# A change to a kernel

A Trainium2 kernel in raw Bass. Each change is traced through the code before it is run; then its result is given, and at the end why.

## The kernel

This version passes the check below.

~~~python
from contextlib import ExitStack
import concourse.bass as bass
from concourse import mybir
F32 = mybir.dt.float32
BF16 = mybir.dt.bfloat16
F16 = mybir.dt.float16
I32 = mybir.dt.int32
ALU = mybir.AluOpType
ACT = mybir.ActivationFunctionType
AX = mybir.AxisListType
P = 128
B = 1024
T = B // P
S = 16
D = 16
Q = S * D
F = 39
K = 16
H = D
R = 8
GF = P // (2 * R)
G = -(-F // GF)
W = GF * R
HI = 2 * GF
HP = H // 2
N1, N2 = 512, 256
M1, M2 = N1 // P, N2 // P
DC = 16
EPAD = Q + 2 * R
GA = 3
FIELDS_A = 10
LP = 125
LMAX = 10
T2 = T // 2
HB = T2 * P
def window_grid():
    width = S * K
    grid = []
    for g in range(G):
        fields = range(g * GF, min((g + 1) * GF, F))
        bounds = [(max(0, (width * i + width - 1) // F - R + 1), width * i // F) for i in fields]
        fits = [(q0, step) for q0 in range(bounds[0][0], bounds[0][1] + 1) for step in (6, 7)
                if all(lo <= q0 + 13 * (n // 2) + step * (n % 2) <= hi for n, (lo, hi) in enumerate(bounds))]
        grid.append(fits[0])
    return grid
GRID = window_grid()
assert GRID[GA][0] >= FIELDS_A * D - R and GRID[GA - 1][0] + 13 * 3 + 7 + R <= FIELDS_A * D
def small_tables(rows):
    return [(f, n // LP) for f, n in enumerate(rows) if n % LP == 0 and n <= LP * LMAX]
def tower(nc, ids, small_ids, tables, tab_small, x0, w_top1_z, w_top1_d, w_top2, dense_t, params, meets, consts,
          small, out):
    NS = len(small)
    AT = [sum(j for f, j in small[:n]) for n in range(NS + 1)]
    SLOTS = AT[NS]
    large = [f for f in range(S) if f not in [f for f, j in small]]
    large_a = [f for f in large if f < FIELDS_A]
    large_b = [f for f in large if f >= FIELDS_A]
    late = [[n for n in (2 * t, 2 * t + 1) if n < NS] for t in range(3)]
    assert sum(len(n) for n in late) == NS
    with ExitStack() as ctx:
        def sb(name, shape, dt=F32):
            return ctx.enter_context(nc.sbuf_tensor(name, shape, dt))
        def psum(name, shape, dt=F32):
            return ctx.enter_context(nc.psum_tensor(name, shape, dt))
        def sem(name):
            return ctx.enter_context(nc.semaphore(name))
        ids_sb = sb("ids_sb", [P, T, S], I32)
        cst = sb("cst", [P, P + K + 2 + SLOTS])
        ident = cst[:, 0:P]
        same_k = cst[:, P:P + K]
        of_h = cst[:, P + K:P + K + 2]
        slot_row = cst[:, P + K + 2:]
        meets_sb = sb("meets_sb", [P, G, D, W], BF16)
        params_sb = sb("params_sb", [P, G * K + 2 * H + 2 + M1 + 2 * M2])
        alpha_sb = params_sb[:, 0:G * K].rearrange("p (g k) -> p g k", k=K)
        w_sb = params_sb[:, G * K:G * K + 2 * H].rearrange("p (q h) -> p q h", h=H)
        hv_sb = params_sb[:, G * K + 2 * H:G * K + 2 * H + 2]
        b1_sb = params_sb[:, G * K + 2 * H + 2:][:, 0:M1]
        b2_sb = params_sb[:, G * K + 2 * H + 2 + M1:][:, 0:M2]
        w3_sb = params_sb[:, G * K + 2 * H + 2 + M1 + M2:]
        alpha_pad = sb("alpha_pad", [P, G, 3, 2 * P - K], BF16)
        alpha3 = alpha_pad[:, :, :, P - K:P]
        alpha_r = sb("alpha_r", [P, 2, G, K])
        wbd = sb("wbd", [P, 2, H, K])
        a1t_sb = sb("a1t_sb", [P, 2, 2, P])
        coef = sb("coef", [P, G, HP, 2, K])
        w1_sb = sb("w1_sb", [P, 2, N1])
        w1d_sb = sb("w1d_sb", [DC, N1])
        w2_sb = sb("w2_sb", [P, M1, N2])
        dense_sb = sb("dense_sb", [DC, B])
        tab_sb = sb("tab_sb", [LP, SLOTS, D])
        tab3 = sb("tab3", [LP, SLOTS, 3, D], BF16)
        tab_r = sb("tab_r", [LP, SLOTS, D])
        ids_bc = sb("ids_bc", [LP, NS, B], F16)
        onehot = sb("onehot", [LP, SLOTS, HB], BF16)
        x_rep = sb("x_rep", [P, 2, G, HP, P])
        e_sb = sb("e_sb", [P, T, EPAD])
        e_both = sb("e_both", [P, 2, G, R, 2, GF])
        early = sb("early", [P, max(G * HP * P, NS * B)])
        x_sb = early[:, 0:G * HP * P].rearrange("p (g c b) -> p g c b", g=G, c=HP)
        ids_wide = early[0:LP, 0:NS * B].bitcast(I32).rearrange("p (a n b) -> p a n b", a=2, n=NS)
        z_sb = sb("z_sb", [P, 2, 2, P])
        h1_sb = sb("h1_sb", [P, M1, P])
        h2_sb = sb("h2_sb", [P, M2, P])
        y_sb = sb("y_sb", [P, T])
        ea = [psum(f"ea{i}", [P, 4, P]) for i in range(2)]
        eb = [psum(f"eb{i}", [P, 4, P]) for i in range(2)]
        hp1 = [psum(f"hp1_{i}", [P, 4, P]) for i in range(2)]
        zp = psum("zp", [P, 4, P])
        hp2 = psum("hp2", [P, 4, P])
        h2_ps, y_ps = hp2[:, 0:M2, :], hp2[:, M2, 0:1]
        s_ids = sem("s_ids")
        s_cst = sem("s_cst")
        s_params = sem("s_params")
        s_meets = [sem(f"s_meets_{i}") for i in range(3)]
        s_small_ids = [sem(f"s_small_ids_{i}") for i in range(4)]
        s_tab = sem("s_tab")
        s_w1 = sem("s_w1")
        s_w2 = sem("s_w2")
        s_xa = [sem("s_xa_0"), sem("s_xa_1")]
        s_xb = [sem("s_xb_0"), sem("s_xb_1")]
        s_ea = [sem("s_ea_0"), sem("s_ea_1")]
        s_eb = [sem("s_eb_0"), sem("s_eb_1")]
        e_pad = sem("e_pad")
        ids_cast = sem("ids_cast")
        tab_step = sem("tab_step")
        tab_ready = sem("tab_ready")
        oh_ready = sem("oh_ready")
        oh_done = sem("oh_done")
        oh_taken = sem("oh_taken")
        split_step = sem("split_step")
        alpha_split = sem("alpha_split")
        wbd_ready = sem("wbd_ready")
        pad_ready = sem("pad_ready")
        a1t_done = sem("a1t_done")
        a1t_copied = sem("a1t_copied")
        coef_done = sem("coef_done")
        coef_ready = sem("coef_ready")
        wina_ready = sem("wina_ready")
        winb_ready = sem("winb_ready")
        eta_done = sem("eta_done")
        etb_done = sem("etb_done")
        x_ready = sem("x_ready")
        z_done = sem("z_done")
        z_ready = sem("z_ready")
        h1_done = sem("h1_done")
        h1_ready = sem("h1_ready")
        h2_done = sem("h2_done")
        h2_ready = sem("h2_ready")
        y_done = sem("y_done")
        y_ready = sem("y_ready")
        s_out = sem("s_out")
        def flat(bank):
            return bank.rearrange("p a b -> p (a b)")
        def a1t_bank(g):
            return [zp, hp2][g % 2][:, 0:2, 0:W]
        def coef_bank(g):
            return flat(ea[g % 2][:, 0:2, :])
        def oh_bank(half, n):
            bank = [eb, hp1][half][n % 2]
            return flat(bank[:])[:, 0:T2 * 3 * D].rearrange("p (t s d) -> p t s d", s=3, d=D)
        block = ctx.enter_context(nc.Block())
        @block.sync
        def _(sp):
            sp.dma_start(ids_sb[:], ids.rearrange("(p t) f -> p t f", t=T)).then_inc(s_ids, 16)
            def load_small_ids(half, ns, landed):
                sp.dma_start(ids_wide[:, half, ns, :],
                             small_ids[:, half, ns, :].broadcast_to([LP, ns.stop - ns.start, HB])).then_inc(landed, 16)
            def load_meets(n, gs):
                sp.dma_start(meets_sb[:, gs], meets[:, gs]).then_inc(s_meets[n], 16)
            load_small_ids(0, slice(0, 1), s_small_ids[0])
            sp.dma_start(params_sb[:], params).then_inc(s_params, 16)
            sp.dma_start(cst[:], consts).then_inc(s_cst, 16)
            load_meets(0, slice(0, 1))
            sp.dma_start(tab_sb[:], tab_small).then_inc(s_tab, 16)
            load_small_ids(0, slice(1, 3), s_small_ids[1])
            load_meets(1, slice(1, 3))
            load_small_ids(0, slice(3, NS), s_small_ids[2])
            load_meets(2, slice(3, G))
            load_small_ids(1, slice(0, NS), s_small_ids[3])
            def load_x0(t, slot, gs, landed):
                src = x0[bass.ds(t, 1), gs.start:gs.stop].rearrange("t g q n -> q (t g) n")
                for place in range(R):
                    sp.dma_start(x_rep[HI * place:HI * (place + 1), slot, gs.start:gs.stop, :, :]
                                 .rearrange("q g c b -> q g (c b)"), src).then_inc(landed, 16)
            load_x0(0, 0, range(GA), s_xa[0])
            load_x0(0, 0, range(GA, G), s_xb[0])
            sp.dma_start(w1_sb[:], w_top1_z.rearrange("(q p) n -> p q n", p=P)).then_inc(s_w1, 16)
            sp.dma_start(w1d_sb[:], w_top1_d).then_inc(s_w1, 16)
            sp.dma_start(dense_sb[:], dense_t).then_inc(s_w1, 16)
            sp.dma_start(w2_sb[:], w_top2.rearrange("(m p) n -> p m n", p=P)).then_inc(s_w2, 16)
            load_x0(1, 1, range(GA), s_xa[1])
            load_x0(1, 1, range(GA, G), s_xb[1])
            with sp.Fori(1, T // 2) as i:
                for slot in range(2):
                    sp.wait_ge(x_ready, (2 * i + slot - 2) * G + GA)
                    load_x0(2 * i + slot, slot, range(GA), s_xa[slot])
                    sp.wait_ge(x_ready, (2 * i + slot - 1) * G)
                    load_x0(2 * i + slot, slot, range(GA, G), s_xb[slot])
            sp.wait_ge(y_ready, T)
            sp.dma_start(out.rearrange("(p t) o -> p (t o)", t=T), y_sb[:]).then_inc(s_out, 16)
            sp.wait_ge(s_out, 16)
        @block.gpsimd
        def _(pool):
            nc.gpsimd.memset(e_sb[:, :, Q:], 0.0).then_inc(e_pad, 1)
            pool.wait_ge(s_ids, 16)
            for t in range(T):
                for s_e, fields in ((s_ea, large_a), (s_eb, large_b)):
                    if t >= 2:
                        pool.wait_ge(s_e[t % 2], 16 * len(fields) * (t // 2))
                    for f in fields:
                        pool.indirect_dma_start(e_sb[:, t, f * D:(f + 1) * D], None, tables[f],
                                                bass.IndirectOffsetOnAxis(ids_sb[:, t, f:f + 1], 0))\
                            .then_inc(s_e[t % 2], 16)
        @block.tensor
        def _(pe):
            def look_up(half, n):
                pe.wait_ge(oh_ready, half * NS + n + 1)
                if half == 0 and n >= 2:
                    pe.wait_ge(oh_taken, n - 1)
                for c in range(T2):
                    for j in range(AT[n], AT[n + 1]):
                        last = nc.tensor.matmul(oh_bank(half, n)[:, c, :, :], onehot[:, j, c * P:(c + 1) * P],
                                                tab3[:, j, :, :], start=(j == AT[n]), stop=(j == AT[n + 1] - 1))
                last.then_inc(oh_done, 1)
            def a1t(g):
                if g in (0, 1, 3):
                    pe.wait_ge(s_meets[(g + 1) // 2], 16)
                if g >= 2:
                    pe.wait_ge(a1t_copied, g - 1)
                for dh in range(2):
                    for d in range(D // 2):
                        for part in range(3):
                            first = dh == 0 and d == 0 and part == 0
                            last = nc.tensor.matmul(
                                a1t_bank(g)[:, dh, :], alpha_pad[:, g, part, P - K - K * d:2 * P - K - K * d],
                                meets_sb[:, g, dh * D // 2 + d, :], start=first,
                                stop=(d == D // 2 - 1 and part == 2), skip_group_check=True)
                last.then_inc(a1t_done, 1)
            def coefficients(g):
                pe.wait_ge(a1t_copied, g + 1)
                if g >= 2:
                    pe.wait_ge(coef_ready, g - 1)
                for dh in range(2):
                    last = nc.tensor.matmul(coef_bank(g), a1t_sb[:, g % 2, dh, :], wbd[:, dh, :, :],
                                            start=(dh == 0), stop=(dh == 1))
                last.then_inc(coef_done, 1)
            pe.wait_ge(alpha_split, 1)
            a1t(0)
            a1t(1)
            pe.wait_ge(wbd_ready, 1)
            pe.wait_ge(s_cst, 16)
            coefficients(0)
            a1t(2)
            coefficients(1)
            pe.wait_ge(tab_ready, 1)
            for n in range(NS):
                look_up(0, n)
                if n + 3 < G:
                    a1t(n + 3)
                if n + 2 < G:
                    coefficients(n + 2)
            pe.wait_ge(oh_taken, NS)
            def windows_a(t, slot):
                pe.wait_ge(wina_ready, t + 1)
                for g in range(GA):
                    last = nc.tensor.transpose(ea[slot][:, g, :],
                                               e_both[:, slot, g].rearrange("p r h i -> p (r h i)"), ident)
                last.then_inc(eta_done, 1)
            def windows_b(t, slot):
                pe.wait_ge(winb_ready, t + 1)
                for g in range(GA, G):
                    last = nc.tensor.transpose(eb[slot][:, g - GA, :],
                                               e_both[:, slot, g].rearrange("p r h i -> p (r h i)"), ident)
                last.then_inc(etb_done, 1)
            def z_sum(t, slot, g):
                pe.wait_ge(x_ready, t * G + g + 1)
                for pair in range(HP):
                    zh, c = pair // 4, pair % 4
                    last = nc.tensor.matmul(zp[32 * c:32 * c + 32, zh, :],
                                            coef[:, g, pair, :, :].rearrange("p h k -> p (h k)"),
                                            x_sb[:, g, pair, :],
                                            start=(g == 0 and zh == 0), stop=(g == G - 1), skip_group_check=True)
                last.then_inc(z_done, 1)
            def layer1(t, slot):
                for m in range(M1):
                    nc.tensor.matmul(hp1[m // 2][:, m % 2, :], w1d_sb[:, m * P:(m + 1) * P],
                                     dense_sb[:, bass.ds(t * P, P)], start=(m % 2 == 0), stop=False,
                                     skip_group_check=True)
                pe.wait_ge(z_ready, t + 1)
                for half in range(2):
                    for m in range(M1 // 2):
                        cols = slice((2 * half + m) * P, (2 * half + m + 1) * P)
                        for k in range(2):
                            last = nc.tensor.matmul(hp1[half][:, m, :], w1_sb[:, k, cols], z_sb[:, slot, k, :],
                                                    start=False, stop=(k == 1), skip_group_check=True)
                    last.then_inc(h1_done, 1)
            def layer2(t):
                for k in range(M1):
                    pe.wait_ge(h1_ready, M1 * t + k + 1)
                    for m in range(M2):
                        last = nc.tensor.matmul(h2_ps[:, m, :], w2_sb[:, k, m * P:(m + 1) * P], h1_sb[:, k, :],
                                                start=(k == 0 and m == 0), stop=(k == M1 - 1), skip_group_check=True)
                last.then_inc(h2_done, 1)
            def layer3(t):
                pe.wait_ge(h2_ready, t + 1)
                for k in range(M2):
                    last = nc.tensor.matmul(y_ps, h2_sb[:, k, :], w3_sb[:, k:k + 1],
                                            start=(k == 0), stop=(k == M2 - 1))
                last.then_inc(y_done, 1)
            def chunk(t, slot, first=False, last=False, looked_up=0):
                if not first:
                    if looked_up:
                        pe.wait_ge(oh_taken, looked_up)
                    layer1(t - 1, 1 - slot)
                windows_b(t, slot)
                z_sum(t, slot, 0)
                z_sum(t, slot, 1)
                if not first:
                    layer2(t - 1)
                lookups = late[t] if isinstance(t, int) and t < len(late) else []
                for n in lookups[0:1]:
                    look_up(1, n)
                z_sum(t, slot, 2)
                if not last:
                    windows_a(t + 1, 1 - slot)
                z_sum(t, slot, 3)
                for n in lookups[1:]:
                    look_up(1, n)
                if not first:
                    layer3(t - 1)
                z_sum(t, slot, 4)
            pe.wait_ge(coef_ready, G)
            windows_a(0, 0)
            pe.wait_ge(s_w1, 48)
            pe.wait_ge(s_w2, 16)
            chunk(0, 0, first=True)
            chunk(1, 1, looked_up=NS + late[0][-1] + 1)
            chunk(2, 0, looked_up=NS + late[1][-1] + 1)
            pe.wait_ge(oh_taken, 2 * NS)
            with pe.Fori(0, 2) as i:
                chunk(2 * i + 3, 1)
                chunk(2 * i + 4, 0)
            chunk(T - 1, 1, last=True)
            layer1(T - 1, 1)
            layer2(T - 1)
            layer3(T - 1)
        @block.vector
        def _(dve):
            steps = [0]
            def step(ins):
                steps[0] += 1
                ins.then_inc(split_step, 1)
                dve.wait_ge(split_step, steps[0])
            def make_onehots(half, n):
                dve.wait_ge(ids_cast, half * NS + n + 1)
                if half == 1:
                    dve.wait_ge(oh_done, n + 1)
                for j in range(AT[n], AT[n + 1]):
                    last = nc.vector.tensor_scalar(onehot[:, j, :], ids_bc[:, n, half * HB:(half + 1) * HB],
                                                   slot_row[0:LP, j:j + 1], None, ALU.is_equal)
                last.then_inc(oh_ready, 1)
            def take_rows(half, n):
                dve.wait_ge(oh_done, half * NS + n + 1)
                f = small[n][0]
                nc.vector.tensor_reduce(e_sb[:, T2 * half:T2 * (half + 1), f * D:(f + 1) * D],
                                        oh_bank(half, n).rearrange("p t s d -> p t d s"),
                                        AX.X, ALU.add).then_inc(oh_taken, 1)
            nc.vector.memset(alpha_pad[:], 0.0).then_inc(pad_ready, 1)
            dve.wait_ge(pad_ready, 1)
            dve.wait_ge(s_params, 16)
            step(nc.vector.tensor_copy(alpha3[:, :, 0, :], alpha_sb))
            step(nc.vector.tensor_tensor(alpha_r[:, 0], alpha_sb, alpha3[:, :, 0, :], ALU.subtract))
            step(nc.vector.tensor_copy(alpha3[:, :, 1, :], alpha_r[:, 0]))
            nc.vector.tensor_tensor(alpha3[:, :, 2, :], alpha_r[:, 0], alpha3[:, :, 1, :], ALU.subtract)\
              .then_inc(alpha_split, 1)
            dve.wait_ge(s_cst, 16)
            for dh in range(2):
                last = nc.vector.scalar_tensor_tensor(
                    out=wbd[:, dh, :, :], in0=w_sb[:, dh, :].unsqueeze(2).broadcast_to([P, H, K]),
                    scalar=hv_sb[:, dh:dh + 1], in1=same_k.unsqueeze(1).broadcast_to([P, H, K]),
                    op0=ALU.mult, op1=ALU.mult)
            last.then_inc(wbd_ready, 1)
            for n in range(NS):
                make_onehots(0, n)
                if n == 1:
                    dve.wait_ge(tab_step, 1)
                    nc.vector.tensor_tensor(tab_r[:], tab_sb[:], tab3[:, :, 0, :], ALU.subtract).then_inc(tab_step, 1)
                if n == 2:
                    dve.wait_ge(tab_step, 3)
                    nc.vector.tensor_tensor(tab3[:, :, 2, :], tab_r[:], tab3[:, :, 1, :], ALU.subtract)\
                      .then_inc(tab_ready, 1)
                if n >= 2:
                    take_rows(0, n - 2)
            take_rows(0, NS - 2)
            take_rows(0, NS - 1)
            def products(t, slot, uses, g):
                if isinstance(t, int) and t == 0 and g == 0:
                    dve.wait_ge(ids_cast, 2 * NS)
                if g == 0:
                    dve.wait_ge(s_xa[slot], 16 * R * (uses + 1))
                    dve.wait_ge(eta_done, t + 1)
                if g == GA:
                    dve.wait_ge(s_xb[slot], 16 * R * (uses + 1))
                    dve.wait_ge(etb_done, t + 1)
                if not (isinstance(t, int) and t == 0):
                    dve.wait_ge(z_done, (t - 1) * G + g + 1)
                window = ea[slot][:, g, :] if g < GA else eb[slot][:, g - GA, :]
                nc.vector.tensor_tensor(x_sb[:, g, :, :], x_rep[:, slot, g, :, :],
                                        window.unsqueeze(1).broadcast_to([P, HP, P]), ALU.mult).then_inc(x_ready, 1)
            for t in range(3):
                for g in range(G):
                    products(t, t % 2, t // 2, g)
                    if g % 2 == 0 and g // 2 < len(late[t]):
                        make_onehots(1, late[t][g // 2])
                    if g == GA:
                        take_rows(1, late[t][0])
                for n in late[t][1:]:
                    take_rows(1, n)
            with dve.Fori(0, 2) as i:
                for g in range(G):
                    products(2 * i + 3, 1, i + 1, g)
                for g in range(G):
                    products(2 * i + 4, 0, i + 2, g)
            for g in range(G):
                products(T - 1, 1, T // 2 - 1, g)
        @block.scalar
        def _(act):
            def cast_ids(half, n):
                nc.scalar.copy(ids_bc[:, n, half * HB:(half + 1) * HB], ids_wide[:, half, n, :]).then_inc(ids_cast, 1)
            def copy_a1t(g):
                act.wait_ge(a1t_done, g + 1)
                if g >= 2:
                    act.wait_ge(coef_done, g - 1)
                for dh in range(2):
                    last = nc.scalar.copy(
                        a1t_sb[:, g % 2, dh, :].rearrange("p (r h i) -> p r h i", h=2, i=GF),
                        a1t_bank(g)[:, dh, :].rearrange("p (r i) -> p r i", i=GF).unsqueeze(2).broadcast_to([P, R, 2, GF]))
                last.then_inc(a1t_copied, 1)
            def copy_coefficients(g):
                act.wait_ge(coef_done, g + 1)
                found = coef_bank(g).rearrange("p (c h k) -> p c h k", h=2, k=K)
                for h in range(2):
                    last = nc.scalar.activation(coef[:, g, :, h, :], found[:, :, h, :], ACT.Copy,
                                                scale=of_h[:, h:h + 1])
                last.then_inc(coef_ready, 1)
            def take_windows(t, slot, gs):
                for g in gs:
                    q0, stp = GRID[g]
                    base = e_sb[:, bass.ds(t, 1), q0:q0 + R]
                    src = bass.AP(tensor=base.tensor, offset=base.offset,
                                  ap=[base.ap[0], [1, R], [0, 2], [13, GF // 2], [stp, 2]])
                    last = nc.scalar.copy(e_both[:, slot, g].rearrange("p r h (j m) -> p r h j m", m=2), src)
                return last
            def windows_a(t, slot, uses):
                act.wait_ge(s_ea[slot], 16 * len(large_a) * (uses + 1))
                if not (isinstance(t, int) and t < 2):
                    act.wait_ge(eta_done, t - 1)
                take_windows(t, slot, range(GA)).then_inc(wina_ready, 1)
            def windows_b(t, slot, uses):
                act.wait_ge(s_eb[slot], 16 * len(large_b) * (uses + 1))
                if not (isinstance(t, int) and t < 2):
                    act.wait_ge(etb_done, t - 1)
                take_windows(t, slot, range(GA, G)).then_inc(winb_ready, 1)
            def copy_z(t, slot):
                act.wait_ge(z_done, (t + 1) * G)
                nc.scalar.copy(z_sb[:, slot, :, :], zp[:, 0:2, :]).then_inc(z_ready, 1)
            def relu1(t):
                for m in range(M1):
                    act.wait_ge(h1_done, 2 * t + 1 + m // 2)
                    nc.scalar.activation(h1_sb[:, m, :], hp1[m // 2][:, m % 2, :], ACT.Relu,
                                         bias=b1_sb[:, m:m + 1]).then_inc(h1_ready, 1)
            def relu2(t):
                act.wait_ge(h2_done, t + 1)
                for m in range(M2):
                    last = nc.scalar.activation(h2_sb[:, m, :], h2_ps[:, m, :], ACT.Relu, bias=b2_sb[:, m:m + 1])
                last.then_inc(h2_ready, 1)
            def copy_y(t):
                act.wait_ge(y_done, t + 1)
                nc.scalar.copy(y_sb[:, bass.ds(t, 1)], y_ps).then_inc(y_ready, 1)
            def chunk(t, slot, uses, first=False, last=False, late_rows=False):
                windows_b(t, slot, uses)
                if not first:
                    relu1(t - 1)
                if late_rows:
                    act.wait_ge(oh_taken, 2 * NS)
                if not last:
                    windows_a(t + 1, 1 - slot, uses + slot)
                if not first:
                    relu2(t - 1)
                    copy_y(t - 1)
                copy_z(t, slot)
            act.wait_ge(s_small_ids[0], 16)
            cast_ids(0, 0)
            act.wait_ge(s_tab, 16)
            nc.scalar.copy(tab3[:, :, 0, :], tab_sb[:]).then_inc(tab_step, 1)
            act.wait_ge(s_small_ids[1], 16)
            cast_ids(0, 1)
            cast_ids(0, 2)
            act.wait_ge(s_cst, 16)
            copy_a1t(0)
            act.wait_ge(s_small_ids[2], 16)
            cast_ids(0, 3)
            act.wait_ge(tab_step, 2)
            nc.scalar.copy(tab3[:, :, 1, :], tab_r[:]).then_inc(tab_step, 1)
            copy_a1t(1)
            copy_coefficients(0)
            for n in range(4, NS):
                cast_ids(0, n)
            for g in range(2, G):
                copy_a1t(g)
                copy_coefficients(g - 1)
            copy_coefficients(G - 1)
            act.wait_ge(s_small_ids[3], 16)
            for n in range(NS):
                cast_ids(1, n)
            act.wait_ge(e_pad, 1)
            act.wait_ge(oh_taken, NS)
            windows_a(0, 0, 0)
            chunk(0, 0, 0, first=True)
            chunk(1, 1, 0)
            chunk(2, 0, 1)
            with act.Fori(0, 2) as i:
                chunk(2 * i + 3, 1, i + 1, late_rows=True)
                chunk(2 * i + 4, 0, i + 2)
            chunk(T - 1, 1, T // 2 - 1, last=True)
            relu1(T - 1)
            relu2(T - 1)
            copy_y(T - 1)
def kernel(**inputs):
    import numpy as np
    import ml_dtypes
    import concourse.bacc as bacc
    from concourse.bass_utils import run_bass_kernel_spmd as run
    nc = bacc.Bacc("TRN2", target_bir_lowering=False, num_devices=1)
    arrays = {}
    def give(name, a):
        a = np.ascontiguousarray(a)
        arrays["in_" + name] = a
        return nc.dram_tensor("in_" + name, a.shape, mybir.dt.from_np(a.dtype), kind="ExternalInput").ap()
    dense = np.asarray(inputs["dense_ctx"])
    w_top1 = np.asarray(inputs["W_top1"])
    ids = give("ids", inputs["ids"])
    tables = [give(f"tbl_{f}", inputs[f"tbl_{f}"]) for f in range(S)]
    x0_rows = np.zeros((B, G * GF, H), np.float32)
    x0_rows[:, 0:F] = np.asarray(inputs["r_x0"])
    x0 = give("r_x0", x0_rows.reshape(P, T, G, GF, HP, 2).transpose(1, 2, 5, 3, 4, 0).reshape(T, G, HI, HP * P))
    w_top1_z = give("w_top1_z", w_top1[0:K * H].reshape(K, H, N1).transpose(1, 0, 2).reshape(K * H, N1))
    w_top1_d = give("w_top1_d", w_top1[K * H:])
    w_top2 = give("w_top2", inputs["W_top2"])
    dense_t = give("dense_t", dense.reshape(P, T, DC).transpose(2, 1, 0).reshape(DC, B))
    alpha_rows = np.zeros((G * P, K), np.float32)
    alpha_rows[0:S * F] = np.asarray(inputs["L0_rec_alpha"])
    params = give("params", np.concatenate(
        [alpha_rows.reshape(G, P, K).transpose(1, 0, 2).reshape(P, G * K),
         np.asarray(inputs["L0_rec_w"]).transpose(2, 0, 1).reshape(2, P, H).transpose(1, 0, 2).reshape(P, 2 * H),
         np.asarray(inputs["L0_rec_hv"])[:, :, 0].T.reshape(2, P).T,
         np.asarray(inputs["b_top1"]).reshape(M1, P).T,
         np.asarray(inputs["b_top2"]).reshape(M2, P).T,
         np.asarray(inputs["W_top3"]).reshape(M2, P).T], axis=1))
    small = small_tables([inputs[f"tbl_{f}"].shape[0] for f in range(S)])
    tab_small = give("tab_small", np.concatenate([np.asarray(inputs[f"tbl_{f}"]).reshape(LP, j, D) for f, j in small],
                                                 axis=1))
    ids_small = np.asarray(inputs["ids"])[:, [f for f, j in small]]
    small_ids = give("small_ids", ids_small.reshape(P, 2, T2, len(small)).transpose(1, 3, 2, 0)
                     .reshape(1, 2, len(small), HB))
    starts = np.array([q0 + 13 * (m // 2) + step * (m % 2) for q0, step in GRID for m in range(GF)])
    n = np.arange(P)[:, None, None, None, None]
    g = np.arange(G)[None, :, None, None, None]
    d = np.arange(D)[None, None, :, None, None]
    i = np.arange(GF)[None, None, None, None, :]
    r = np.arange(R)[None, None, None, :, None]
    field = g * GF + i
    flat = D * (g * P + n) + d
    meet = (n // S == i) & (field < F) & (flat // F == starts[field] + r)
    meets = give("meets", meet.reshape(P, G, D, W).astype(ml_dtypes.bfloat16))
    p = np.arange(P)[:, None]
    of_h = p % HI // GF == np.arange(2)[None, :]
    rows = [p * j + np.arange(j)[None, :] for f, j in small]
    consts = give("consts", np.concatenate(
        [np.eye(P), p % K == np.arange(K)[None, :], of_h] + rows, axis=1).astype(np.float32))
    out = nc.dram_tensor("out_y", (B, 1), F32, kind="ExternalOutput").ap()
    tower(nc, ids, small_ids, tables, tab_small, x0, w_top1_z, w_top1_d, w_top2, dense_t, params, meets, consts,
          small, out)
    result = run(nc, [arrays], core_ids=[0])
    return result.results[0]["out_y"]
~~~

## The check

Each version is built for the chip and then run in the instruction-level simulator with its race detector on. The run must end, and the outputs must be finite and agree with the reference within bounds. A version can fail by a data race, a semaphore race, a deadlock, NaN or inf, wrong values, a read of memory that it has not written, or a refusal by the build. The simulator fills memory that was never written with NaN and refuses most reads of bytes that still belong to an earlier tile.

## Change 1, to the kernel above

~~~diff
--- before.py
+++ after.py
@@ -55,8 +55,14 @@
     large = [f for f in range(S) if f not in [f for f, j in small]]
     large_a = [f for f in large if f < FIELDS_A]
     large_b = [f for f in large if f >= FIELDS_A]
-    late = [[n for n in (2 * t, 2 * t + 1) if n < NS] for t in range(3)]
-    assert sum(len(n) for n in late) == NS
+    NA = len([f for f, j in small if f < FIELDS_A])
+    late = [[n] for n in range(NA, NS)]
+    assert len(late) <= 3
+    oh_at = [2 * AT[n] for n in range(NA + 1)]
+    for n in range(NA + 1, NS):
+        oh_at.append(AT[n] - AT[NA + 1])
+    assert AT[NS] - AT[NA + 1] <= 2 * AT[1]
+    OH_SLOTS = 2 * AT[NA] + small[NA][1]
     with ExitStack() as ctx:
         def sb(name, shape, dt=F32):
             return ctx.enter_context(nc.sbuf_tensor(name, shape, dt))
@@ -80,7 +86,7 @@
         w3_sb = params_sb[:, G * K + 2 * H + 2 + M1 + M2:]
         alpha_pad = sb("alpha_pad", [P, G, 3, 2 * P - K], BF16)
         alpha3 = alpha_pad[:, :, :, P - K:P]
-        alpha_r = sb("alpha_r", [P, 2, G, K])
+        alpha_r = sb("alpha_r", [P, G, K])
         wbd = sb("wbd", [P, 2, H, K])
         a1t_sb = sb("a1t_sb", [P, 2, 2, P])
         coef = sb("coef", [P, G, HP, 2, K])
@@ -88,17 +94,17 @@
         w1d_sb = sb("w1d_sb", [DC, N1])
         w2_sb = sb("w2_sb", [P, M1, N2])
         dense_sb = sb("dense_sb", [DC, B])
-        tab_sb = sb("tab_sb", [LP, SLOTS, D])
         tab3 = sb("tab3", [LP, SLOTS, 3, D], BF16)
-        tab_r = sb("tab_r", [LP, SLOTS, D])
         ids_bc = sb("ids_bc", [LP, NS, B], F16)
-        onehot = sb("onehot", [LP, SLOTS, HB], BF16)
+        onehot = sb("onehot", [LP, OH_SLOTS, HB], BF16)
         x_rep = sb("x_rep", [P, 2, G, HP, P])
+        tab_sb, tab_r = [x_rep[0:LP, 1, g].rearrange("p c b -> p (c b)")[:, 0:SLOTS * D]
+                         .rearrange("p (j d) -> p j d", d=D) for g in range(2)]
         e_sb = sb("e_sb", [P, T, EPAD])
         e_both = sb("e_both", [P, 2, G, R, 2, GF])
         early = sb("early", [P, max(G * HP * P, NS * B)])
         x_sb = early[:, 0:G * HP * P].rearrange("p (g c b) -> p g c b", g=G, c=HP)
-        ids_wide = early[0:LP, 0:NS * B].bitcast(I32).rearrange("p (a n b) -> p a n b", a=2, n=NS)
+        ids_wide = early[0:LP, 0:NS * B].bitcast(I32).rearrange("p (n b) -> p n b", n=NS)
         z_sb = sb("z_sb", [P, 2, 2, P])
         h1_sb = sb("h1_sb", [P, M1, P])
         h2_sb = sb("h2_sb", [P, M2, P])
@@ -113,7 +119,7 @@
         s_cst = sem("s_cst")
         s_params = sem("s_params")
         s_meets = [sem(f"s_meets_{i}") for i in range(3)]
-        s_small_ids = [sem(f"s_small_ids_{i}") for i in range(4)]
+        s_small_ids = [sem(f"s_small_ids_{i}") for i in range(3)]
         s_tab = sem("s_tab")
         s_w1 = sem("s_w1")
         s_w2 = sem("s_w2")
@@ -156,28 +162,37 @@
             return [zp, hp2][g % 2][:, 0:2, 0:W]
         def coef_bank(g):
             return flat(ea[g % 2][:, 0:2, :])
-        def oh_bank(half, n):
-            bank = [eb, hp1][half][n % 2]
-            return flat(bank[:])[:, 0:T2 * 3 * D].rearrange("p (t s d) -> p t s d", s=3, d=D)
+        def batch_part(n, late_part):
+            return slice(0, T) if n < NA else slice(T2, T) if late_part else slice(0, T2)
+        def oh_of(n, late_part, j):
+            if n < NA:
+                at = oh_at[n] + 2 * (j - AT[n])
+                return onehot[:, at:at + 2, :].rearrange("p a b -> p (a b)")
+            return onehot[:, oh_at[n] + j - AT[n], :]
+        def oh_bank(n, late_part):
+            chunks = batch_part(n, late_part)
+            bank = hp1[0] if late_part else eb[n % 2]
+            return flat(bank[:])[:, 0:(chunks.stop - chunks.start) * 3 * D].rearrange("p (t s d) -> p t s d", s=3, d=D)
+        def lookup_at(n, late_part):
+            return NS + n - NA if late_part else n
         block = ctx.enter_context(nc.Block())
         @block.sync
         def _(sp):
             sp.dma_start(ids_sb[:], ids.rearrange("(p t) f -> p t f", t=T)).then_inc(s_ids, 16)
-            def load_small_ids(half, ns, landed):
-                sp.dma_start(ids_wide[:, half, ns, :],
-                             small_ids[:, half, ns, :].broadcast_to([LP, ns.stop - ns.start, HB])).then_inc(landed, 16)
+            def load_small_ids(ns, landed):
+                sp.dma_start(ids_wide[:, ns, :],
+                             small_ids[:, ns, :].broadcast_to([LP, ns.stop - ns.start, B])).then_inc(landed, 16)
             def load_meets(n, gs):
                 sp.dma_start(meets_sb[:, gs], meets[:, gs]).then_inc(s_meets[n], 16)
-            load_small_ids(0, slice(0, 1), s_small_ids[0])
+            load_small_ids(slice(0, 1), s_small_ids[0])
             sp.dma_start(params_sb[:], params).then_inc(s_params, 16)
             sp.dma_start(cst[:], consts).then_inc(s_cst, 16)
             load_meets(0, slice(0, 1))
-            sp.dma_start(tab_sb[:], tab_small).then_inc(s_tab, 16)
-            load_small_ids(0, slice(1, 3), s_small_ids[1])
+            sp.dma_start(tab_sb, tab_small).then_inc(s_tab, 16)
+            load_small_ids(slice(1, NA), s_small_ids[1])
             load_meets(1, slice(1, 3))
-            load_small_ids(0, slice(3, NS), s_small_ids[2])
+            load_small_ids(slice(NA, NS), s_small_ids[2])
             load_meets(2, slice(3, G))
-            load_small_ids(1, slice(0, NS), s_small_ids[3])
             def load_x0(t, slot, gs, landed):
                 src = x0[bass.ds(t, 1), gs.start:gs.stop].rearrange("t g q n -> q (t g) n")
                 for place in range(R):
@@ -189,6 +204,7 @@
             sp.dma_start(w1d_sb[:], w_top1_d).then_inc(s_w1, 16)
             sp.dma_start(dense_sb[:], dense_t).then_inc(s_w1, 16)
             sp.dma_start(w2_sb[:], w_top2.rearrange("(m p) n -> p m n", p=P)).then_inc(s_w2, 16)
+            sp.wait_ge(tab_ready, 1)
             load_x0(1, 1, range(GA), s_xa[1])
             load_x0(1, 1, range(GA, G), s_xb[1])
             with sp.Fori(1, T // 2) as i:
@@ -214,13 +230,15 @@
                             .then_inc(s_e[t % 2], 16)
         @block.tensor
         def _(pe):
-            def look_up(half, n):
-                pe.wait_ge(oh_ready, half * NS + n + 1)
-                if half == 0 and n >= 2:
+            def look_up(n, late_part):
+                pe.wait_ge(oh_ready, lookup_at(n, late_part) + 1)
+                if not late_part and n >= 2:
                     pe.wait_ge(oh_taken, n - 1)
-                for c in range(T2):
+                chunks = batch_part(n, late_part)
+                for c in range(chunks.stop - chunks.start):
                     for j in range(AT[n], AT[n + 1]):
-                        last = nc.tensor.matmul(oh_bank(half, n)[:, c, :, :], onehot[:, j, c * P:(c + 1) * P],
+                        last = nc.tensor.matmul(oh_bank(n, late_part)[:, c, :, :],
+                                                oh_of(n, late_part, j)[:, c * P:(c + 1) * P],
                                                 tab3[:, j, :, :], start=(j == AT[n]), stop=(j == AT[n + 1] - 1))
                 last.then_inc(oh_done, 1)
             def a1t(g):
@@ -253,14 +271,15 @@
             coefficients(0)
             a1t(2)
             coefficients(1)
+            coefficients(2)
             pe.wait_ge(tab_ready, 1)
-            for n in range(NS):
-                look_up(0, n)
-                if n + 3 < G:
-                    a1t(n + 3)
-                if n + 2 < G:
-                    coefficients(n + 2)
-            pe.wait_ge(oh_taken, NS)
+            look_up(0, False)
+            a1t(3)
+            look_up(1, False)
+            coefficients(3)
+            a1t(4)
+            look_up(2, False)
+            coefficients(4)
             def windows_a(t, slot):
                 pe.wait_ge(wina_ready, t + 1)
                 for g in range(GA):
@@ -308,36 +327,41 @@
                     last = nc.tensor.matmul(y_ps, h2_sb[:, k, :], w3_sb[:, k:k + 1],
                                             start=(k == 0), stop=(k == M2 - 1))
                 last.then_inc(y_done, 1)
-            def chunk(t, slot, first=False, last=False, looked_up=0):
+            def chunk(t, slot, first=False, last=False):
                 if not first:
-                    if looked_up:
-                        pe.wait_ge(oh_taken, looked_up)
+                    if isinstance(t, int) and t < len(late):
+                        pe.wait_ge(oh_taken, NS + sum(len(n) for n in late[:t]))
                     layer1(t - 1, 1 - slot)
-                windows_b(t, slot)
-                z_sum(t, slot, 0)
+                if first:
+                    for n in range(NA, NS):
+                        look_up(n, False)
+                    z_sum(t, slot, 0)
+                    pe.wait_ge(oh_taken, NS)
+                    windows_b(t, slot)
+                else:
+                    windows_b(t, slot)
+                    z_sum(t, slot, 0)
                 z_sum(t, slot, 1)
                 if not first:
                     layer2(t - 1)
-                lookups = late[t] if isinstance(t, int) and t < len(late) else []
-                for n in lookups[0:1]:
-                    look_up(1, n)
                 z_sum(t, slot, 2)
                 if not last:
                     windows_a(t + 1, 1 - slot)
                 z_sum(t, slot, 3)
-                for n in lookups[1:]:
-                    look_up(1, n)
+                if isinstance(t, int) and t < len(late):
+                    for n in late[t]:
+                        look_up(n, True)
                 if not first:
                     layer3(t - 1)
                 z_sum(t, slot, 4)
             pe.wait_ge(coef_ready, G)
             windows_a(0, 0)
+            chunk(0, 0, first=True)
             pe.wait_ge(s_w1, 48)
             pe.wait_ge(s_w2, 16)
-            chunk(0, 0, first=True)
-            chunk(1, 1, looked_up=NS + late[0][-1] + 1)
-            chunk(2, 0, looked_up=NS + late[1][-1] + 1)
-            pe.wait_ge(oh_taken, 2 * NS)
+            chunk(1, 1)
+            chunk(2, 0)
+            pe.wait_ge(oh_taken, 2 * NS - NA)
             with pe.Fori(0, 2) as i:
                 chunk(2 * i + 3, 1)
                 chunk(2 * i + 4, 0)
@@ -352,27 +376,30 @@
                 steps[0] += 1
                 ins.then_inc(split_step, 1)
                 dve.wait_ge(split_step, steps[0])
-            def make_onehots(half, n):
-                dve.wait_ge(ids_cast, half * NS + n + 1)
-                if half == 1:
+            def make_onehots(n, late_part):
+                dve.wait_ge(ids_cast, n + 1)
+                if late_part:
                     dve.wait_ge(oh_done, n + 1)
+                elif n > NA:
+                    dve.wait_ge(oh_done, 1)
+                chunks = batch_part(n, late_part)
                 for j in range(AT[n], AT[n + 1]):
-                    last = nc.vector.tensor_scalar(onehot[:, j, :], ids_bc[:, n, half * HB:(half + 1) * HB],
+                    last = nc.vector.tensor_scalar(oh_of(n, late_part, j), ids_bc[:, n, chunks.start * P:chunks.stop * P],
                                                    slot_row[0:LP, j:j + 1], None, ALU.is_equal)
                 last.then_inc(oh_ready, 1)
-            def take_rows(half, n):
-                dve.wait_ge(oh_done, half * NS + n + 1)
+            def take_rows(n, late_part):
+                dve.wait_ge(oh_done, lookup_at(n, late_part) + 1)
                 f = small[n][0]
-                nc.vector.tensor_reduce(e_sb[:, T2 * half:T2 * (half + 1), f * D:(f + 1) * D],
-                                        oh_bank(half, n).rearrange("p t s d -> p t d s"),
+                nc.vector.tensor_reduce(e_sb[:, batch_part(n, late_part), f * D:(f + 1) * D],
+                                        oh_bank(n, late_part).rearrange("p t s d -> p t d s"),
                                         AX.X, ALU.add).then_inc(oh_taken, 1)
             nc.vector.memset(alpha_pad[:], 0.0).then_inc(pad_ready, 1)
             dve.wait_ge(pad_ready, 1)
             dve.wait_ge(s_params, 16)
             step(nc.vector.tensor_copy(alpha3[:, :, 0, :], alpha_sb))
-            step(nc.vector.tensor_tensor(alpha_r[:, 0], alpha_sb, alpha3[:, :, 0, :], ALU.subtract))
-            step(nc.vector.tensor_copy(alpha3[:, :, 1, :], alpha_r[:, 0]))
-            nc.vector.tensor_tensor(alpha3[:, :, 2, :], alpha_r[:, 0], alpha3[:, :, 1, :], ALU.subtract)\
+            step(nc.vector.tensor_tensor(alpha_r[:], alpha_sb, alpha3[:, :, 0, :], ALU.subtract))
+            step(nc.vector.tensor_copy(alpha3[:, :, 1, :], alpha_r[:]))
+            nc.vector.tensor_tensor(alpha3[:, :, 2, :], alpha_r[:], alpha3[:, :, 1, :], ALU.subtract)\
               .then_inc(alpha_split, 1)
             dve.wait_ge(s_cst, 16)
             for dh in range(2):
@@ -381,22 +408,24 @@
                     scalar=hv_sb[:, dh:dh + 1], in1=same_k.unsqueeze(1).broadcast_to([P, H, K]),
                     op0=ALU.mult, op1=ALU.mult)
             last.then_inc(wbd_ready, 1)
-            for n in range(NS):
-                make_onehots(0, n)
-                if n == 1:
-                    dve.wait_ge(tab_step, 1)
-                    nc.vector.tensor_tensor(tab_r[:], tab_sb[:], tab3[:, :, 0, :], ALU.subtract).then_inc(tab_step, 1)
-                if n == 2:
-                    dve.wait_ge(tab_step, 3)
-                    nc.vector.tensor_tensor(tab3[:, :, 2, :], tab_r[:], tab3[:, :, 1, :], ALU.subtract)\
-                      .then_inc(tab_ready, 1)
-                if n >= 2:
-                    take_rows(0, n - 2)
-            take_rows(0, NS - 2)
-            take_rows(0, NS - 1)
+            make_onehots(0, False)
+            dve.wait_ge(tab_step, 1)
+            nc.vector.tensor_tensor(tab_r, tab_sb, tab3[:, :, 0, :], ALU.subtract).then_inc(tab_step, 1)
+            make_onehots(1, False)
+            dve.wait_ge(tab_step, 3)
+            nc.vector.tensor_tensor(tab3[:, :, 2, :], tab_r, tab3[:, :, 1, :], ALU.subtract).then_inc(tab_ready, 1)
+            make_onehots(2, False)
+            take_rows(0, False)
+            take_rows(1, False)
+            make_onehots(3, False)
+            take_rows(2, False)
+            make_onehots(4, False)
+            take_rows(3, False)
+            make_onehots(5, False)
+            take_rows(4, False)
             def products(t, slot, uses, g):
                 if isinstance(t, int) and t == 0 and g == 0:
-                    dve.wait_ge(ids_cast, 2 * NS)
+                    dve.wait_ge(ids_cast, NS)
                 if g == 0:
                     dve.wait_ge(s_xa[slot], 16 * R * (uses + 1))
                     dve.wait_ge(eta_done, t + 1)
@@ -411,12 +440,13 @@
             for t in range(3):
                 for g in range(G):
                     products(t, t % 2, t // 2, g)
-                    if g % 2 == 0 and g // 2 < len(late[t]):
-                        make_onehots(1, late[t][g // 2])
-                    if g == GA:
-                        take_rows(1, late[t][0])
-                for n in late[t][1:]:
-                    take_rows(1, n)
+                    if t == 0 and g == 0:
+                        take_rows(5, False)
+                    if g == 2:
+                        for n in late[t]:
+                            make_onehots(n, True)
+                for n in late[t]:
+                    take_rows(n, True)
             with dve.Fori(0, 2) as i:
                 for g in range(G):
                     products(2 * i + 3, 1, i + 1, g)
@@ -426,8 +456,8 @@
                 products(T - 1, 1, T // 2 - 1, g)
         @block.scalar
         def _(act):
-            def cast_ids(half, n):
-                nc.scalar.copy(ids_bc[:, n, half * HB:(half + 1) * HB], ids_wide[:, half, n, :]).then_inc(ids_cast, 1)
+            def cast_ids(n):
+                nc.scalar.copy(ids_bc[:, n, :], ids_wide[:, n, :]).then_inc(ids_cast, 1)
             def copy_a1t(g):
                 act.wait_ge(a1t_done, g + 1)
                 if g >= 2:
@@ -478,12 +508,10 @@
             def copy_y(t):
                 act.wait_ge(y_done, t + 1)
                 nc.scalar.copy(y_sb[:, bass.ds(t, 1)], y_ps).then_inc(y_ready, 1)
-            def chunk(t, slot, uses, first=False, last=False, late_rows=False):
+            def chunk(t, slot, uses, first=False, last=False):
                 windows_b(t, slot, uses)
                 if not first:
                     relu1(t - 1)
-                if late_rows:
-                    act.wait_ge(oh_taken, 2 * NS)
                 if not last:
                     windows_a(t + 1, 1 - slot, uses + slot)
                 if not first:
@@ -491,37 +519,39 @@
                     copy_y(t - 1)
                 copy_z(t, slot)
             act.wait_ge(s_small_ids[0], 16)
-            cast_ids(0, 0)
+            cast_ids(0)
             act.wait_ge(s_tab, 16)
-            nc.scalar.copy(tab3[:, :, 0, :], tab_sb[:]).then_inc(tab_step, 1)
+            nc.scalar.copy(tab3[:, :, 0, :], tab_sb).then_inc(tab_step, 1)
             act.wait_ge(s_small_ids[1], 16)
-            cast_ids(0, 1)
-            cast_ids(0, 2)
+            cast_ids(1)
             act.wait_ge(s_cst, 16)
             copy_a1t(0)
+            act.wait_ge(tab_step, 2)
+            nc.scalar.copy(tab3[:, :, 1, :], tab_r).then_inc(tab_step, 1)
+            copy_a1t(1)
+            cast_ids(2)
+            copy_coefficients(0)
+            copy_a1t(2)
+            copy_coefficients(1)
             act.wait_ge(s_small_ids[2], 16)
-            cast_ids(0, 3)
-            act.wait_ge(tab_step, 2)
-            nc.scalar.copy(tab3[:, :, 1, :], tab_r[:]).then_inc(tab_step, 1)
-            copy_a1t(1)
-            copy_coefficients(0)
-            for n in range(4, NS):
-                cast_ids(0, n)
-            for g in range(2, G):
-                copy_a1t(g)
-                copy_coefficients(g - 1)
-            copy_coefficients(G - 1)
-            act.wait_ge(s_small_ids[3], 16)
-            for n in range(NS):
-                cast_ids(1, n)
+            cast_ids(3)
+            copy_coefficients(2)
+            cast_ids(4)
+            copy_a1t(3)
+            copy_coefficients(3)
+            cast_ids(5)
+            copy_a1t(4)
+            copy_coefficients(4)
             act.wait_ge(e_pad, 1)
+            act.wait_ge(oh_taken, NA)
+            windows_a(0, 0, 0)
             act.wait_ge(oh_taken, NS)
-            windows_a(0, 0, 0)
             chunk(0, 0, 0, first=True)
             chunk(1, 1, 0)
             chunk(2, 0, 1)
             with act.Fori(0, 2) as i:
-                chunk(2 * i + 3, 1, i + 1, late_rows=True)
+                chunk(2 * i + 3, 1, i + 1)
+                act.wait_ge(oh_taken, 2 * NS - NA)
                 chunk(2 * i + 4, 0, i + 2)
             chunk(T - 1, 1, T // 2 - 1, last=True)
             relu1(T - 1)
@@ -562,8 +592,7 @@
     tab_small = give("tab_small", np.concatenate([np.asarray(inputs[f"tbl_{f}"]).reshape(LP, j, D) for f, j in small],
                                                  axis=1))
     ids_small = np.asarray(inputs["ids"])[:, [f for f, j in small]]
-    small_ids = give("small_ids", ids_small.reshape(P, 2, T2, len(small)).transpose(1, 3, 2, 0)
-                     .reshape(1, 2, len(small), HB))
+    small_ids = give("small_ids", ids_small.reshape(P, T, len(small)).transpose(2, 1, 0).reshape(1, len(small), B))
     starts = np.array([q0 + 13 * (m // 2) + step * (m % 2) for q0, step in GRID for m in range(GF)])
     n = np.arange(P)[:, None, None, None, None]
     g = np.arange(G)[None, :, None, None, None]
~~~

### Trace

1. Hunks in order.
 - `late`, `NA`, `oh_at` and `OH_SLOTS` replace the two-per-chunk plan. The written-out calls use n = 0..5 with 3, 4, 5 late, so NS = 6 and NA = 3.
 - `alpha_r` loses a dimension. `tab_sb` and `tab_r` become views of `x_rep` slot 1. `onehot` is resized and `ids_wide` becomes `[LP, NS, B]`. One `s_small_ids` semaphore goes.
 - `batch_part`, `oh_of` and `lookup_at` are new, and `oh_bank` is rewritten. Banks are `eb[n % 2]` early and `hp1[0]` late.
 - SP: full-batch id loads, and `sp.wait_ge(tab_ready, 1)` before the slot 1 loads.
 - PE: set-up order changes. Lookups 3..5 move into `chunk(0)`, `windows_b(0)` follows `z_sum(0)`, and the weight waits move after `chunk(0)`.
 - DVE: one-hot and row-taking order changes, with a lookup tail inside products.
 - ACT: cast order changes. `windows_a(0)` waits for `oh_taken` 3, and the wait for 9 comes before `chunk(2i+4)`.
 - Host: `small_ids` layout changes.

2. One-hot slots. `oh_at` is 0, 2·AT1, 2·AT2, 2·AT3, then 0 and AT5−AT4: six entries. Tables 0..2 take two 512-column slots per j, and table 3 ends at `OH_SLOTS`. Do tables 4 and 5 overwrite live data? They lie in table 0's 2·AT1 slots, as the assertion requires. `elif n > NA: dve.wait_ge(oh_done, 1)` makes `look_up(0)` finish first. The late rebuild of table n waits for `oh_done` n+1, which is `look_up(n, False)`. The two ranges for 4 and 5 are adjacent and disjoint.

3. Ids. The host gives column t·128+p for table n. Late columns are 512:1024, rows t = 4..7, matching `e_sb[:, 4:8]`. `cast_ids(1)` and `cast_ids(2)` follow semaphore 1 (slice 1:3); casts 3..5 follow semaphore 2 (slice 3:6). `x_sb` covers 5·8·128 = 5120 floats of `early` and `ids_wide` covers 6144. The first product waits for `ids_cast` 6, all the casts that exist, so the overwrite is ordered.

4. `tab_sb` and `tab_r` lie in `x_rep[0:125, 1, 0]` and `[.., 1, 1]`, 1024 floats each. Can `load_x0(1, 1, ...)` land too early? Their readers are the ACT copy (`tab_step` 1), the DVE subtract (2), the ACT copy (3) and the DVE subtract that raises `tab_ready`. That last one is issued after `tab_step >= 3`, so `tab_ready` 1 implies all four. SP waits for it. Slot 0 loads touch other bytes. The wait cannot block its own cause: ids, params, constants, meets and tables are all issued earlier on SP.

5. PE and ACT set-up, checked for a cycle.
 - PE: a1t 0, 1, coef 0, a1t 2, coef 1, coef 2, lookup 0, a1t 3, lookup 1, coef 3, a1t 4, lookup 2, coef 4.
 - ACT: a1t 0, tab part 1, a1t 1, cast 2, coef 0, a1t 2, coef 1, cast 3, coef 2, cast 4, a1t 3, coef 3, cast 5, a1t 4, coef 4.
 - `coefficients(2)` needs `a1t_copied` 3 and `coef_ready` 1. ACT gives both, since copy 2 needs only `a1t_done` 3 and `coef_done` 1.
 - `look_up(0)` needs `tab_ready`. DVE reaches it after cast 1 and tab part 1, neither needing a lookup.
 - `coefficients(3)` needs `a1t_copied` 4 and `coef_ready` 2; ACT's copy 3 needs `a1t_done` 4, issued before. `a1t(4)` reuses zp after `a1t_copied` 3. `coefficients(4)` needs 5 and `coef_ready` 3. No cycle.

6. Early lookups. `look_up(2)` into eb[0] waits for `oh_taken` 1. Lookup 3 into eb[1] waits for 2, lookup 4 into eb[0] for 3, lookup 5 into eb[1] for 4: each time the previous reader of that bank. Eight chunks of 48 columns are 384 floats, 1536 B of a 2048 B bank. Every chunk's group closes before the next `start`, so the bank-wide bit clear that the Trainium skill describes in PSUM — Partial Sum Buffer harms no open sum.

7. Entry to chunk 0. DVE runs make 3, take 2, make 4, take 3, make 5, take 4, product 0, take 5. Take 3 needs `oh_done` 4. PE reaches lookup 3 after `coef_ready` 5 and `windows_a(0)`, which needs ACT's `oh_taken` 3, supplied by take 2. Lookups 4 and 5 need makes 4 and 5; take 3, between those makes, needs only lookup 3. `z_sum(0)` needs product 0, which needs `eta_done` 1, already issued. Take 5 needs lookup 5, which precedes `z_sum(0)`. PE then waits for `oh_taken` 6 and writes `windows_b(0)` into eb[0]. ACT's own wait for 6 is met too. No cycle.

8. Does ACT's `windows_a(0)`, released at 3, read rows still unwritten? Groups 0..2 end below column 160 by the module assertion. Small tables with f < 10 are 0..2, taken for all eight t. Takes 3..5 write columns from 160 up, so they neither feed nor race this read. `windows_b(0)` follows `oh_taken` 6, covering t = 0..3.

9. Late rows t = 4..7. The first `windows_b` needing them is t = 4, in `chunk(2i+4)` at i = 0, directly after `act.wait_ge(oh_taken, 9)`. The earlier `windows_a(4)` in chunk 3 reads only columns below 160. At i = 1 the wait is already met. Last chunk, t = 7, after the loop: satisfied.

10. hp1[0] conflict? Chunk 0's late lookup 3 finds it unused. Chunk 1: PE waits for `oh_taken` 7 before `layer1(0)`. `layer2(0)` waits for `h1_ready` 1..4, so ACT has read both hp1 banks before lookup 4. Chunk 2 waits for 8, with `h1_ready` 8 before lookup 5. The loop waits for 9. Counts agree: six early and three late increments. Late `oh_ready` indices are 7, 8, 9, made after product 2, while PE asks after `z_sum(3)`. DVE's take comes after product 4 and needs only that lookup, which PE issues before `z_sum(4)`; this holds again at t = 1 and t = 2.

11. zp: `z_sum(0, 0, 0)` now precedes `windows_b`, but all a1t reads of zp ended before `coef_ready` 5. Chunk 1 restarts zp after `z_ready` 1. The moved weight waits still precede `layer1(0)`, the first reader of w1 and dense.

12. Space. Everything except `onehot`, `tab3` and slot constants sums to about 139.7 KB. `onehot` costs 1 KiB per `OH_SLOTS`, leaving about 70 slots under 208 KiB. The table sizes are not printed, so neither this total nor the assertion `AT[NS] - AT[NA + 1] <= 2 * AT[1]` can be settled. The new views are plain merges of contiguous dimensions, with legal dtypes.

13. Weighing: no race, cycle or wrong row was found. The riskiest new access is the x0 load over `tab_sb`/`tab_r`, closed by `sp.wait_ge(tab_ready, 1)`; next comes the one-hot overlay, closed by `dve.wait_ge(oh_done, 1)`. The residual risk is the unprinted table sizes. The forecast is a pass.

Verdict before the run: it passes the check (chance of passing: 88 in 100).

### Result

The version passed the check.

## Why change 1 passed

A near version failed with a data race:

~~~text
PsumBankConflict: PSUM bank conflict (core 0): PE WRITE(hp1_0) and the earlier DVE READ(hp1_0) both use PSUM bank 4, partitions 0-31, and nothing orders them: the earlier instruction is DVE instruction #115 and engine PE is only synchronized with DVE instructions through #114.
Prior Instruction I-1881 : DVE TensorReduce wait:S[oh_done]>=9 out=[dt.float32@e_sb_set+1328:[[2176, 128], [272, 4], [1, 16]]] in=[dt.float32@hp1_0_set:[[512, 128], [48, 4], [1, 16], [16, 3]]] op=AluOpType.add axis=AxisListType.X  update:S[oh_taken]++1
[cut]
~~~

From that version to this one:

~~~diff
--- before.py
+++ after.py
@@ -330,5 +330,5 @@
             def chunk(t, slot, first=False, last=False):
                 if not first:
-                    if isinstance(t, int) and 1 <= t <= len(late):
+                    if isinstance(t, int) and t < len(late):
                         pe.wait_ge(oh_taken, NS + sum(len(n) for n in late[:t]))
                     layer1(t - 1, 1 - slot)
@@ -362,4 +362,5 @@
             chunk(1, 1)
             chunk(2, 0)
+            pe.wait_ge(oh_taken, 2 * NS - NA)
             with pe.Fori(0, 2) as i:
                 chunk(2 * i + 3, 1)
~~~

The tightest place is bank `hp1[0]`, which holds both layer 1 sums and the late lookups. In the passing version `look_up(5, True)` in `chunk(2, 0)` fills it, `take_rows(5, True)` reads it, and `layer1` of the first loop trip overwrites it. `pe.wait_ge(oh_taken, 2 * NS - NA)` before `pe.Fori(0, 2)` waits for 9: six early takes and three late ones.

The near version lacks that line. Its changed condition does not replace it. For t = 1 and 2 both forms wait for 7 and 8, and in the loop t is no `int`. The message names a DVE TensorReduce waiting for `oh_done` >= 9, which is `lookup_at(5, True) + 1`. It reads `hp1_0` against an unordered PE write. That write is likely the `w1d_sb` matmul of `layer1`. PE is known to be behind DVE only through #114, likely the last product of t = 2, since `z_sum(t, slot, 4)` waits for that product but no wait on PE before that `layer1` covers the take issued after it.

The kernel before the change had `pe.wait_ge(oh_taken, 2 * NS)` at the same place. The rule is the message's bank conflict; the Trainium skill's PSUM page states it too, per bank and quadrant of partitions.

On a chip. No chip run of this version is shown, and a pass in the simulator leaves that open.

The trace in hindsight. The forecast was right. Step 10 decided it: waits of 7 and 8 before `layer1(0)` and `layer1(1)`, then "The loop waits for 9", with six early and three late increments. Recounting the waits, the one-hot ranges, the 1536 B lookup and the 139.7 KB sum gives the same values. Step 13 ranks the x0 load and the one-hot overlay as riskiest and does not rank the `hp1[0]` wait, though step 10 had closed it. Step 12 rested on unprinted table sizes; the pass settles that the build found space and that `assert AT[NS] - AT[NA + 1] <= 2 * AT[1]` held.

To carry over. When lookups borrow a PSUM bank between uses in an unrolled prologue, check that the last borrowed read is waited for before the loop's first write. A wait under `if isinstance(t, int) and ...` is not added inside a `Fori` in which t is no `int`.
